# A change to a kernel

A Trainium2 kernel in Tile for eight cores. Each change is traced through the code before it is run; then its result is given, and at the end why.

## The inputs

From the reference program:

~~~python
kernel_name = 'mk_flamingo_gated_d1_seqx_r4_59e8da'
~~~

The reference program's inputs, by name, type and shape, before any split over the cores:

~~~text
x: bfloat16 [4, 512, 512]
fside_BxS2xS2_0: bfloat16 [4, 512, 512]
ctx_1024: bfloat16 [4, 512, 256]
g_xattn: bfloat16 [1]
g_ffn: bfloat16 [1]
L0_ffn_gate_w: bfloat16 [16, 512]
L0_ffn_w_gate: bfloat16 [16, 512, 352]
L0_ffn_w_up: bfloat16 [16, 512, 352]
L0_ffn_w_down: bfloat16 [16, 352, 512]
L0_ffn_ws_gate: bfloat16 [512, 704]
L0_ffn_ws_up: bfloat16 [512, 704]
L0_ffn_ws_down: bfloat16 [704, 512]
~~~

## The kernel

This version passes the check below. Parts that the changes do not touch are left out, as marked.

~~~python
import concourse.bass as bass
from concourse import mybir
from concourse.libnrt import ArmIdentity, get_dma_mask_from_physical
F32 = mybir.dt.float32
BF = mybir.dt.bfloat16
F16 = mybir.dt.float16
I32 = mybir.dt.int32
U32 = mybir.dt.uint32
ALU = mybir.AluOpType
AF = mybir.ActivationFunctionType
AX = mybir.AxisListType
E = mybir.EngineType
GROUPS = [list(range(8))]
CORES = ("core_a", "core_b", "hbm")
PAIRS = ("core_a", "core_b")
EPS = 1e-6
LN_EPS = 1e-5
MAGIC = 1536.0
BIG = 2048.0
ROWS = 2304
MCH = [(0, 128), (128, 128), (256, 96)]
SCH = [(0, 128), (128, 128), (256, 128), (384, 128), (512, 128), (640, 64)]
def input_shard_spec():
    return {
        "x": (PAIRS, "hbm", None),
        "fside_BxS2xS2_0": (PAIRS, None, None),
        "ctx_1024": (PAIRS, None, None),
        "L0_ffn_w_gate": (CORES, None, None),
        "L0_ffn_w_up": (CORES, None, None),
        "L0_ffn_w_down": (CORES, None, None),
    }
def kernel(tc, ins, outs):
    nc = tc.nc
    V, S, G, T = nc.vector, nc.scalar, nc.gpsimd, nc.tensor
# ... lines 35 to 37 left out
    def after(ins_, *events):
        for e in events:
            tc.add_manual_dep(
                ins_.ins, e.ins.name,
                mybir.DependencyInfo(mybir.DependencyClass.Sync, mybir.DependencyReason.DATA),
                reason="load order",
            )
        return ins_
# ... lines 46 to 53 left out
    ):
        def st(shape, dt=F32, name=None, pool=None, **k):
            return (pool or sp).tile(shape, dt, name=name, **k)
        def ps(shape, dt=F32):
            return pp.tile(shape, dt, name="ps", tag="ps")
        def fl(t):
            return t[:].rearrange("p a b -> p (a b)")
        pid = nc.partition_id()
        x_sb = st([128, 2, 512], BF, "x_sb", wp)
# ... lines 63 to 78 left out
        xg = nc.dram_tensor("xg", [2560, 528], BF)
        yp = nc.dram_tensor("yp", [ROWS, 512], BF)
        e255d = nc.dram_tensor("e255d", [16, 512], BF)
# ... lines 82 to 87 left out
        zero = st([128, 1056], BF, "zero", cp)
        V.memset(zero[:, 0:512], 0.0)
        lneps = st([128, 1], F32, "lneps", cp)
        V.memset(lneps[:], LN_EPS)
        warm = st([128, 1], F32, "warm", cp)
        def table(f):
            S.activation(warm[:], lneps[:], f)
# ... lines 95 to 104 left out
        V.tensor_scalar(out=id32[:], in0=iota_f[:], scalar1=col[:], scalar2=None, op0=ALU.is_equal)
        idb = st([128, 128], BF, "idb", cp)
# ... lines 107 to 109 left out
        hot = fp.tile([128, 512], F32, name="hot")
        def heat(n, cols=512):
            for _ in range(n):
                T.matmul(hot[:, 0:cols], zero[:, 0:128], zero[:, 0:cols], start=True, stop=True)
# ... lines 114 to 119 left out
        with cc_ctx as cc:
            sems = cc.sems
            def send(i, dst, src, **kind):
                return cc.remote_dma_broadcast_einops(dst, src, remote_sem=sems[i], **kind)
            def bcast(i, dst, src, **kind):
                inc = send(i, dst, src, **kind)
                return cc.wait_inc(sems[i], inc, acquire=[dst])
            def stats(src, j, mv):
                b6 = rp.tile([128, 6], F32, name="b6")
                V.bn_stats(out=b6[:], in_=src)
                V.bn_aggr(out=mv[:, j], in_=b6[:])
            def rowbc(colt, n, b=None, lo=0):
                b = b or ps([128, n, 128])
                for c in range(n):
                    T.transpose(b[:, lo + c], colt[:, lo + c:lo + c + 1].broadcast_to([128, 128]), id32[:])
                return b
# ... lines 136 to 157 left out
            def iota_part(i):
                G.tensor_scalar(out=iotaL[:, 32 * i:32 * i + 32], in0=iota_i[:, 32 * i:32 * i + 32].unsqueeze(2).broadcast_to([128, 32, 16]), scalar1=-BIG, scalar2=None, op0=ALU.add)
# ... lines 160 to 167 left out
            for j in range(2):
                stats(x_sb[:, j], j, mv)
                S.activation(sd[:, j:j + 1], mv[:, j, 1:2], AF.Sqrt, bias=lneps[:])
            pT = []
            for j in range(2):
                V.reciprocal(rs[:, j:j + 1], sd[:, j:j + 1])
                V.tensor_scalar(out=xn[:, j], in0=x_sb[:, j], scalar1=mv[:, j, 0:1], scalar2=rs[:, j:j + 1], op0=ALU.subtract, op1=ALU.mult)
                p = ps([128, 4, 128])
                for c in range(4):
                    T.transpose(p[:, c], xn[:, j, c * 128:(c + 1) * 128], id32[:])
                pT.append(p)
            heat(4)
            for c in range(2):
                S.activation(aw[:, 2 * c:2 * c + 2], w_sb[:, 2 * c:2 * c + 2], AF.Abs)
            ta = st([128, 2, 512], BF, "ta")
            V.tensor_tensor(out=ta[:, 0], in0=aw[:, 0], in1=aw[:, 1], op=ALU.max)
            V.tensor_reduce(out=amx[:, 0], in_=pT[0][:], axis=AX.X, op=ALU.max, apply_absolute_value=True)
            V.tensor_reduce(out=amx[:, 1], in_=pT[1][:], axis=AX.X, op=ALU.max, apply_absolute_value=True)
            got1 = bcast(0, amx_all[:], fl(amx), repeat="R p f -> S p R f")
            G.memset(zero[:, 512:1056], 0.0)
            iota_part(1)
            iota_part(2)
# ... lines 190 to 194 left out
            def colmax_t(t, n):
                p = ps([128, n, 128], BF)
                for c in range(n):
                    T.transpose(p[:, c], t[:, c * 128:(c + 1) * 128], idb[:])
                return p
            def colmax(p, n, name):
                m = st([128, n], F32, name + "m")
                V.tensor_reduce(out=m[:], in_=p[:], axis=AX.X, op=ALU.max, apply_absolute_value=True)
                m1 = st([128, n], F32, name + "m1")
                V.tensor_scalar(out=m1[:], in0=m[:], scalar1=EPS, scalar2=None, op0=ALU.max)
                r = st([128, n], F32, name + "r")
                V.reciprocal(r[:], m1[:])
                return r
            gwc = st([16, 512], F32, "gwc", cp)
            gsum = st([16, 1], F32, "gsum", cp)
# ... lines 210 to 212 left out
            gjunk = st([16, 512], BF, "gjunk", cp)
            S.activation(gjunk[:], gw_sb[:], AF.Copy, accum_out=gsum[:])
            pm1 = st([128, 4], F32, "pm1")
            V.tensor_reduce(out=pm1[:], in_=amx_all[:, bass.ds((pid // 2) * 2, 2)].rearrange("p r (j c) -> p c r j", c=4), axis=AX.XY, op=ALU.max)
            wr = colmax(cp_, 4, "cw")
            dwT = st([128, 2, 512], BF, "dwT")
            dp = ps([128, 2, 512], BF)
            for o in range(2):
                for c in range(4):
                    T.transpose(dp[:, o, c * 128:(c + 1) * 128], dw_sb[:, c, o * 128:(o + 1) * 128], idb[:])
            S.copy(dwT[:], dp[:])
            heat(6)
            cdm = st([128, 2], F32, "cdm")
            def cd_max(o):
                V.tensor_reduce(out=cdm[:, o:o + 1], in_=dwT[:, o], axis=AX.X, op=ALU.max, apply_absolute_value=True)
            wsg = st([128, 4, 704], BF, "wsg", wp)
            nc.sync.dma_start(out=wsg[:], in_=ins["L0_ffn_ws_gate"].rearrange("(c p) i -> p c i", p=128))
            wsu = st([128, 4, 704], BF, "wsu", wp)
            after(nc.sync.dma_start(out=wsu[:], in_=ins["L0_ffn_ws_up"].rearrange("(c p) i -> p c i", p=128)), got1)
            wg, wu, wd = [], [], []
            def load_expert(k, got=None):
                a = st([128, 4, 352], BF, f"wg{k}", wp)
                ld = nc.sync.dma_start(out=a[:], in_=ins["L0_ffn_w_gate"][k].rearrange("(c p) i -> p c i", p=128))
                if got is not None:
                    after(ld, got)
                b = st([128, 4, 352], BF, f"wu{k}", wp)
                nc.sync.dma_start(out=b[:], in_=ins["L0_ffn_w_up"][k].rearrange("(c p) i -> p c i", p=128))
                c = st([128, 3, 512], BF, f"wd{k}", wp)
                nc.sync.dma_start(out=c[:, 0:2], in_=ins["L0_ffn_w_down"][k, 0:256].rearrange("(c p) h -> p c h", p=128))
                nc.sync.dma_start(out=c[0:96, 2], in_=ins["L0_ffn_w_down"][k, 256:352])
                wg.append(a); wu.append(b); wd.append(c)
            load_expert(0)
            nc.sync.dma_start(out=xg[1024:1280].rearrange("(p j) d -> p (j d)", j=2), in_=zero[:])
            def smooth(mx, n, wr, name):
                pm = mx
                q = st([128, n], F32, name + "q")
                V.scalar_tensor_tensor(out=q[:], in0=pm[:], scalar=EPS, in1=wr[:], op0=ALU.max, op1=ALU.mult)
                s = st([128, n], F32, name + "s")
                S.activation(s[:], q[:], AF.Sqrt)
                s2 = st([128, n], F32, name + "s2")
                V.tensor_scalar(out=s2[:], in0=s[:], scalar1=EPS, scalar2=None, op0=ALU.max)
                r = st([128, n], F32, name + "r")
                V.reciprocal(r[:], s2[:])
                return s2, r
            s1, r1 = smooth(pm1, 4, wr, "sm1")
            cd_max(0)
            sb = rowbc(s1, 4)
            sb2 = rowbc(s1, 4)
            rb = rowbc(r1, 4)
            heat(6)
            sbS = st([128, 512], F32, "sbS")
            rbS = st([128, 512], F32, "rbS")
            def scales(rm, sc, inv):
                V.tensor_scalar(out=sc, in0=rm, scalar1=EPS, scalar2=1.0 / 127.0, op0=ALU.max, op1=ALU.mult)
                V.reciprocal(inv, sc)
            def rowmax(mag, row, acc, n):
                junk = rp.tile([128, n], BF, name=f"junk{n}")
                V.tensor_tensor_reduce(out=junk[:], in0=mag, in1=row, scale=1.0, scalar=0.0, op0=ALU.mult, op1=ALU.max, accum_out=acc)
            def quant(src, inv, nk, eng=None):
                q = rp.tile([128, nk * 128], F16, name=f"q{nk}{eng is V}")
                if eng is V:
                    V.tensor_scalar(out=q[:], in0=src, scalar1=inv, scalar2=MAGIC, op0=ALU.mult, op1=ALU.add)
                else:
                    S.activation(q[:], src, AF.Copy, scale=inv, bias=MAGIC)
                p = ps([128, nk, 128], F16)
                for k in range(nk):
                    T.transpose(p[:, k], q[:, k * 128:(k + 1) * 128], id16[:])
                return p
            def evac(eng, dst, p):
                if eng is S:
                    S.activation(dst, p[:], AF.Copy, bias=-MAGIC)
                else:
                    V.tensor_scalar(out=dst, in0=p[:], scalar1=-MAGIC, scalar2=None, op0=ALU.add)
            ws = st([128, 2, 512], F32, "ws")
            xs = st([128, 2, 512], F32, "xs")
# ... lines 288 to 299 left out
            def mine(t, i):
                return t[:, bass.ds(par + 2 * i, 1)].rearrange("p o d -> p (o d)")
            def w_max(i):
                rowmax(mine(aw, i), fl(sb), w1_(wm, i), 512)
            def x_max(j):
                rowmax(ax[:, j], fl(rb), w1_(xm, j), 512)
            def sc_(rm, sc):
                V.tensor_scalar(out=sc, in0=rm, scalar1=EPS, scalar2=1.0 / 127.0, op0=ALU.max, op1=ALU.mult)
            S.copy(sbS[:], fl(sb2))
# ... lines 309 to 322 left out
            p0 = quant(ws[:, 0], w1_(winv, 0), 4)
            heat(1)
            p1 = quant(ws[:, 1], w1_(winv, 1), 4)
            heat(2)
            evac(S, wqs(0), p0)
            V.reciprocal(xinv[:], xsc[:])
            evac(S, wqs(1), p1)
            for arm in tc.SwitchCoreId([E.Pool], n=128):
                me = arm.logical % 8
                to = ArmIdentity(phys[arm.logical - me + (me ^ 1)], n=128).pa
                mask = get_dma_mask_from_physical(arm.pa.phys, to.phys)
                back = get_dma_mask_from_physical(to.phys, arm.pa.phys)
                cc.remote_dma(wq[:, 1], wq[:, 0], remote_sem=sems[4], pid=to.pnc, routing_id=to.rid, dma_engine_mask=mask)
                gotp = cc.wait_inc(sems[4], bin(back).count("1"), acquire=[wq[:, 1]])
            xscb_p = rowbc(xsc, 2)
            xscb = st([128, 256], F32, "xscb")
            px1 = quant(xs[:, 1], w1_(xinv, 1), 4, V)
            heat(1)
            px0 = quant(xs[:, 0], w1_(xinv, 0), 4)
            heat(1)
            S.copy(xscb[:], fl(xscb_p))
            table(AF.Silu)
            tg = st([128, 2], F32, "tg", cp)
            S.activation(tg[:], gx_sb[:], AF.Tanh)
            evac(V, xq(1), px1)
            evac(V, xq(0), px0)
            cd_max(1)
            cdm1 = st([128, 2], F32, "cdm1")
            V.tensor_scalar(out=cdm1[:], in0=cdm[:], scalar1=EPS, scalar2=None, op0=ALU.max)
            dr = st([128, 2], F32, "dr")
            V.reciprocal(dr[:], cdm1[:])
            iota_part(3)
            G.tensor_scalar(out=gmean[:], in0=gsum[:], scalar1=1.0 / 512.0, scalar2=None, op0=ALU.mult)
            G.tensor_scalar(out=gwc[:], in0=gw_sb[:], scalar1=gmean[:], scalar2=None, op0=ALU.subtract)
            aT = st([128, 2, 256], F32, "aT")
            ama = st([128, 3], F32, "ama")
            hs = st([128, 2, 2, 256], F32, "hs")
            sg = st([128, 2, 256], F32, "sg")
            hp = {}
            for i in range(2):
                for o in range(2):
                    hp[o, i] = ps([128, 256])
                    for k in range(4):
                        T.matmul(hp[o, i][:], ints_of(o)[:, k, i * 128:(i + 1) * 128], xqT[:, k], start=(k == 0), stop=(k == 3))
            def hid(o, i):
                V.scalar_tensor_tensor(out=hs[:, o, i], in0=hp[o, i][:], scalar=w1_(scales_of(o), i), in1=xscb[:], op0=ALU.mult, op1=ALU.mult)
                if i == 0:
                    S.activation(sg[:, o], hs[:, o, 0], AF.Silu)
            def unit(o):
                V.tensor_tensor(out=aT[:, o], in0=sg[:, o], in1=hs[:, o, 1], op=ALU.mult)
            def unit_max(o):
                V.tensor_reduce(out=ama[:, o:o + 1], in_=aT[:, o], axis=AX.X, op=ALU.max, apply_absolute_value=True)
            hid(0, 0)
            hid(1, 0)
            hid(0, 1)
            unit(0)
            hid(1, 1)
            unit(1)
            unit_max(0)
            S.copy(ama[:, 2:3], ama[:, 0:1])
            unit_max(1)
            pg = ps([128, 4, 16])
            for c in range(4):
                T.transpose(pg[:, c], gwc[:, c * 128:(c + 1) * 128], id32[0:16, 0:16])
            got2 = bcast(1, ama_all[:], ama[:], repeat="R p f -> S p R f")
            xT = xs[:, 0].bitcast(BF).rearrange("p (j c q) -> p j c q", j=2, c=4)
            pxT = ps([128, 2, 4, 128], BF)
            for j in range(2):
                for c in range(4):
                    T.transpose(pxT[:, j, c], x_sb[:, j, c * 128:(c + 1) * 128], idb[:])
            table(AF.Sqrt)
            S.copy(gwT[:], pg[:])
            S.copy(xT, pxT[:])
            tmp3 = st([128, 4, 16], F32, "tmp3")
            def split3(eng, src, pieces, n):
                t = tmp3[:, 0:n]
                eng.tensor_copy(pieces[:, :, 0], src[:])
                eng.tensor_tensor(out=t, in0=src[:], in1=pieces[:, :, 0], op=ALU.subtract)
                eng.tensor_copy(pieces[:, :, 1], t)
                eng.tensor_tensor(out=pieces[:, :, 2], in0=t, in1=pieces[:, :, 1], op=ALU.subtract)
            def sum3(out_, p):
                V.tensor_reduce(out=out_[:], in_=p[:].rearrange("p a s e -> p a e s"), axis=AX.X, op=ALU.add)
            gw3 = st([128, 4, 3, 16], BF, "gw3")
            split3(G, gwT, gw3, 4)
            lgx_p = ps([128, 2, 3, 16])
            heat(11)
            fl2 = st([128, 2], F32, "fl2")
            V.scalar_tensor_tensor(out=fl2[:], in0=ama[:, 0:2], scalar=EPS, in1=dr[:], op0=ALU.max, op1=ALU.mult)
            V.tensor_scalar(out=fl2[:], in0=fl2[:], scalar1=EPS * EPS, scalar2=None, op0=ALU.max)
            load_expert(1, gotp)
            wsd = st([128, 6, 512], BF, "wsd", wp)
            after(nc.sync.dma_start(out=wsd[:, 0:5], in_=ins["L0_ffn_ws_down"][0:640].rearrange("(c p) h -> p c h", p=128)), got2)
            nc.sync.dma_start(out=wsd[0:64, 5], in_=ins["L0_ffn_ws_down"][640:704])
            yz = yp[:, :].rearrange("(q p j) d -> p q (j d)", p=128, j=2)
            def zero_rows(q0, q1):
                return nc.sync.dma_start(out=yz[:, q0:q1], in_=zero[:, 0:1024].unsqueeze(1).broadcast_to([128, q1 - q0, 1024]))
            zero_rows(0, 5)
            pair = (pid // 2) * 2 + (pid + 1) % 2
            q3 = st([128, 2], F32, "q3")
            V.tensor_tensor(out=q3[:], in0=ama_all[:, bass.ds(pair, 1), 1:3].rearrange("p o c -> p (o c)"), in1=dr[:], op=ALU.mult)
            V.tensor_tensor(out=q3[:], in0=q3[:], in1=fl2[:], op=ALU.max)
            s3 = st([128, 2], F32, "s3")
            S.activation(s3[:], q3[:], AF.Sqrt)
            r3 = st([128, 2], F32, "r3")
            V.reciprocal(r3[:], s3[:])
            asT = st([128, 2, 256], F32, "asT")
            dm = st([128, 4], F32, "dm")
            am = st([128, 2], F32, "am")
            dsc = st([128, 4], F32, "dsc")
            dinv = st([128, 4], F32, "dinv")
            asc = st([128, 2], F32, "asc")
            ainv = st([128, 2], F32, "ainv")
            dst = st([128, 4], F32, "dst")
            dqT = st([128, 2, 512], BF, "dqT")
            aqT = st([128, 2, 256], BF, "aqT")
            def ds_mul(eng, o, half):
                cs = slice(256 * half, 256 * half + 256)
                if eng is S:
                    S.activation(ws[:, o, cs], dwT[:, o, cs], AF.Copy, scale=s3[:, o:o + 1])
                else:
                    V.tensor_scalar(out=ws[:, o, cs], in0=dwT[:, o, cs], scalar1=s3[:, o:o + 1], scalar2=None, op0=ALU.mult)
            def rows(src, b):
                p = ps([128, 2, 256])
                for c in range(2):
                    for o in range(2):
                        T.transpose(p[:, c, o * 128:(o + 1) * 128], src[:, o, 256 * b + c * 128:256 * b + c * 128 + 128], id32[:])
                return p
            qd = st([128, 4, 256], F16, "qd")
            qb = ws[:, 0].bitcast(BF).rearrange("p (a b) -> p a b", a=4)
            def quant_pair(p, inv, dst_, engs, ev, at=None):
                q = [rp.tile([128, 256], F16, name=f"qd{engs[c] is V}")[:] if at is None else qd[:, at + c] for c in range(2)]
                t = ps([128, 2, 256], F16)
                for c in range(2):
                    src = p[c][:] if isinstance(p, list) else p[:, c]
                    if engs[c] is V:
                        V.tensor_scalar(out=q[c], in0=src, scalar1=w1_(inv, c), scalar2=MAGIC, op0=ALU.mult, op1=ALU.add)
                    else:
                        S.activation(q[c], src, AF.Copy, scale=w1_(inv, c), bias=MAGIC)
                    for k in range(2):
                        T.transpose(t[:, k, c * 128:(c + 1) * 128], q[c][:, k * 128:(k + 1) * 128], id16[:])
                    heat(1, 256)
                return t
            def ints(c):
                V.tensor_scalar(out=qb[:, c], in0=qd[:, c], scalar1=-MAGIC, scalar2=None, op0=ALU.add)
            def row_max(p, m):
                V.tensor_reduce(out=m, in_=p[:], axis=AX.X, op=ALU.max, apply_absolute_value=True)
            ds_mul(S, 0, 0)
            ds_mul(V, 1, 0)
# ... lines 471 to 475 left out
            pd1 = rows(ws, 1)
            pa_ = [ps([128, 256]) for j in range(2)]
            for j in range(2):
                for o in range(2):
                    T.transpose(pa_[j][:, o * 128:(o + 1) * 128], asT[:, o, j * 128:(j + 1) * 128], id32[:])
            heat(1)
            for j in range(2):
                for c in range(4):
                    T.matmul(lgx_p[:, j].rearrange("p s e -> p (s e)"), xT[:, j, c], gw3[:, c].rearrange("p s e -> p (s e)"), start=(c == 0), stop=(c == 3))
            lgx = st([128, 2, 16], F32, "lgx")
            row_max(pd0, dm[:, 0:2])
            row_max(pd1, dm[:, 2:4])
            sc_(dm[:, 0:2], dsc[:, 0:2])
            sc_(dm[:, 2:4], dsc[:, 2:4])
            V.reciprocal(dinv[:, 0:2], dsc[:, 0:2])
            V.reciprocal(dinv[:, 2:4], dsc[:, 2:4])
            G.tensor_scalar(out=dst[:], in0=dsc[:], scalar1=tg[:, 0:1], scalar2=None, op0=ALU.mult)
            for j in range(2):
                row_max(pa_[j], am[:, j:j + 1])
            dscb_p = rowbc(dst, 4)
            dscb = st([128, 512], F32, "dscb")
            te0 = quant_pair(pd0, dinv[:, 0:2], dqT[:, :, 0:256], (S, S), V, 0)
            te1 = quant_pair(pd1, dinv[:, 2:4], dqT[:, :, 256:512], (S, S), V, 2)
            sum3(lgx, lgx_p)
            sc_(am[:], asc[:])
            ints(0)
            V.reciprocal(ainv[:], asc[:])
            ints(1)
            ta_ = quant_pair(pa_, ainv, aqT[:], (S, V), V)
            S.copy(dscb[:], fl(dscb_p))
            evac(V, dqT[:, :, 0:256], te0)
            ints(2)
            ints(3)
            gs_ = st([128, 4, 16], F32, "gs_")
            gs3 = st([128, 4, 3, 16], BF, "gs3")
            gp = ps([128, 2, 3, 16])
            gq = st([128, 2, 16], F32, "gq")
            gq3 = st([128, 2, 3, 16], BF, "gq3")
            G.tensor_tensor(out=gs_[:], in0=gwT[:], in1=dst[:].unsqueeze(2).broadcast_to([128, 4, 16]), op=ALU.mult)
            split3(G, gs_, gs3, 4)
            for k in range(2):
                for c in range(4):
                    T.matmul(gp[:, k].rearrange("p s e -> p (s e)"), qb[:, c, k * 128:(k + 1) * 128], gs3[:, c].rearrange("p s e -> p (s e)"), start=(c == 0), stop=(c == 3))
            evac(V, dqT[:, :, 256:512], te1)
            evac(V, aqT[:], ta_)
            sum3(gq, gp)
            split3(V, gq, gq3, 2)
            x1 = st([128, 2, 512], F32, "x1")
            m8 = st([128, 2, 8], F32, "m8")
            i8 = st([128, 2, 8], U32, "i8")
            mv2 = st([128, 2, 2], F32, "mv2")
            sd2 = st([128, 2], F32, "sd2")
            rs2 = st([128, 2], F32, "rs2")
            nb = st([128, 2], F32, "nb")
            nrs = st([128, 2], F32, "nrs")
            xb = st([128, 2, 512], BF, "xb")
            t1 = st([128, 2, 512], F32, "t1")
            yp_ = []
            for j in range(2):
                y = ps([128, 512])
                for k in range(2):
                    T.matmul(y[:], aqT[:, k, j * 128:(j + 1) * 128], dqT[:, k], start=(k == 0), stop=(k == 1))
                yp_.append(y)
            hiT = st([128, 4, 256], BF, "hiT")
            o12 = st([128, 2, 2, 16], F32, "o12")
            own = st([128, 2, 16], F16, "own")
            lg = st([128, 2, 16], F32, "lg")
            b6 = st([128, 6], F32, "b6x")
            S.activation(t1[:, 1], yp_[1][:], AF.Copy, scale=asc[:, 1:2])
            G.tensor_tensor(out=t1[:, 1], in0=t1[:, 1], in1=dscb[:], op=ALU.mult)
            V.scalar_tensor_tensor(out=t1[:, 0], in0=yp_[0][:], scalar=asc[:, 0:1], in1=dscb[:], op0=ALU.mult, op1=ALU.mult)
            lg2 = ps([128, 2, 3, 16])
            for j in range(2):
                for k in range(2):
                    T.matmul(lg2[:, j].rearrange("p s e -> p (s e)"), aqT[:, k, j * 128:(j + 1) * 128], gq3[:, k].rearrange("p s e -> p (s e)"), start=(k == 0), stop=(k == 1))
            heat(6)
            sum3(lg, lg2)
            for j in range(2):
                V.scalar_tensor_tensor(out=lg[:, j], in0=lg[:, j], scalar=asc[:, j:j + 1], in1=lgx[:, j], op0=ALU.mult, op1=ALU.add)
            V.tensor_tensor(out=x1[:, 0], in0=t1[:, 0], in1=x_sb[:, 0], op=ALU.add)
            for j in range(2):
                V.max(out=m8[:, j], in_=lg[:, j])
            V.bn_stats(out=b6[:], in_=x1[:, 0])
            for j in range(2):
                V.max_index(out=i8[:, j], in_max=m8[:, j], in_values=lg[:, j])
            V.bn_aggr(out=mv2[:, 0], in_=b6[:])
            for e in range(2):
                V.tensor_tensor(out=o12[:, e], in0=iota_f[:, 0:16].unsqueeze(1).broadcast_to([128, 2, 16]), in1=i8[:, :, e:e + 1].broadcast_to([128, 2, 16]), op=ALU.is_equal)
            V.tensor_tensor(out=own[:], in0=o12[:, 0], in1=o12[:, 1], op=ALU.add)
            bcast(2, m_all[:], fl(own), repeat="R p f -> S p R f")
            heat(6)
            z = st([128, 2], F32, "z")
            e2 = st([128, 2, 2], F32, "e2")
            def gather_x(j):
                return send(3, xg[1280 * j:1280 * j + 1024, 0:512].rearrange("(r p) d -> r p d", r=8), xb[:, j], repeat="R p f -> S R p f", local_sem=sems[14])
            S.activation(sd2[:, 0:1], mv2[:, 0, 1:2], AF.Sqrt, bias=lneps[:])
            V.reciprocal(rs2[:, 0:1], sd2[:, 0:1])
            V.tensor_scalar(out=xb[:, 0], in0=x1[:, 0], scalar1=mv2[:, 0, 0:1], scalar2=rs2[:, 0:1], op0=ALU.subtract, op1=ALU.mult)
            inc = gather_x(0)
            V.tensor_tensor(out=x1[:, 1], in0=t1[:, 1], in1=x_sb[:, 1], op=ALU.add)
            V.bn_stats(out=b6[:], in_=x1[:, 1])
            Mk = st([128, 2, 16], F16, "Mk")
            Mkf = fl(Mk)
            cnt = st([32, 1], F16, "cnt")
            ge = st([128, 2, 16], F32, "ge")
            lo = st([128, 2, 16], F16, "lo")
            heat(5)
            R = st([128, 2, 16, 2], F16, "R")
            L = st([128, 2, 128, 16], F16, "L")
            idx = st([128, 2, 2], U32, "idx")
            row = st([128, 2, 2], U32, "row")
            spare = st([128, 2, 2], F32, "spare")
            xe = st([128, 2, 2, 528], BF, "xe")
            V.bn_aggr(out=mv2[:, 1], in_=b6[:])
            S.activation(sd2[:, 1:2], mv2[:, 1, 1:2], AF.Sqrt, bias=lneps[:])
            V.tensor_copy(Mk[:].rearrange("p k (r j) -> p k r j", j=2),
                          m_all[:].rearrange("p r (j e) -> p r j e", j=2)[:, :, :, bass.ds(pid * 2, 2)].rearrange("p r j k -> p k r j"))
            pcnt = ps([32, 1])
            T.matmul(pcnt[:], Mkf, ones[:, 0:1], start=True, stop=True)
            pos = ps([128, 2, 16])
            T.matmul(fl(pos), utri[:], Mkf, start=True, stop=False)
            T.matmul(fl(pos), nbig[:], Mkf, start=False, stop=False)
            table(AF.Exp)
            V.reciprocal(rs2[:, 1:2], sd2[:, 1:2])
            V.tensor_copy(cnt[:], pcnt[:])
            T.matmul(fl(pos), cnt[:].broadcast_to([32, 128]), ut32[:], start=False, stop=True)
            V.tensor_scalar(out=xb[:, 1], in0=x1[:, 1], scalar1=mv2[:, 1, 0:1], scalar2=rs2[:, 1:2], op0=ALU.subtract, op1=ALU.mult)
            inc += gather_x(1)
            heat(2)
            pxb = []
            for j in range(2):
                p = ps([128, 4, 128], BF)
                for c in range(4):
                    T.transpose(p[:, c], xb[:, j, c * 128:(c + 1) * 128], idb[:])
                pxb.append(p)
                heat(1)
            V.tensor_scalar(out=nrs[:], in0=rs2[:], scalar1=-1.0, scalar2=None, op0=ALU.mult)
            V.tensor_scalar(out=ge[:], in0=pos[:], scalar1=128.0 - BIG, scalar2=None, op0=ALU.is_ge)
            V.tensor_tensor(out=nb[:], in0=m8[:, :, 0], in1=nrs[:], op=ALU.mult)
            V.scalar_tensor_tensor(out=lo[:], in0=ge[:], scalar=-128.0, in1=pos[:], op0=ALU.mult, op1=ALU.add)
            G.tensor_tensor(out=R[:, :, :, 1], in0=vc[:].unsqueeze(1).broadcast_to([128, 2, 16]), in1=ge[:], op=ALU.mult)
            G.tensor_tensor(out=R[:, :, :, 0], in0=vc[:].unsqueeze(1).broadcast_to([128, 2, 16]), in1=R[:, :, :, 1], op=ALU.subtract)
            for j in range(2):
                ex = rp.tile([128, 16], F32, name="ex")
                S.activation(ex[:], lg[:, j], AF.Exp, bias=nb[:, j:j + 1], scale=rs2[:, j:j + 1], accum_out=z[:, j:j + 1])
                S.activation(e2[:, j], m8[:, j, 0:2], AF.Exp, bias=nb[:, j:j + 1], scale=rs2[:, j:j + 1])
            for j in range(2):
                S.copy(hiT[:, :, j * 128:(j + 1) * 128], pxb[j][:])
            table(AF.Silu)
            pi = [ps([128, 32, 2]) for k in range(2)]
            def slots(k, i):
                V.tensor_tensor(out=L[:, k, :, i:i + 8], in0=iotaL[:, :, i:i + 8], in1=lo[:, k, i:i + 8].unsqueeze(1).broadcast_to([128, 128, 8]), op=ALU.is_equal)
            last_gather = [None]
            def locate(k):
                for i in range(16):
                    T.matmul(pi[k][:], L[:, k, :, i], R[:, k, i].unsqueeze(1).broadcast_to([128, 32, 2]), start=(i == 0), stop=(i == 15))
            def index(k):
                V.tensor_scalar(out=idx[:, k], in0=pi[k][:, 0], scalar1=1024.0, scalar2=None, op0=ALU.add)
            def gather(k):
                for hh in range(2):
                    last_gather[0] = G.indirect_dma_start(out=xe[:, k, hh], out_offset=None, in_=xg[:, :],
                                         in_offset=bass.IndirectOffsetOnAxis(ap=idx[:, k, hh:hh + 1], axis=0))
            aS = st([128, 6, 256], BF, "aS")
            def up_mm(wt, xT, o, n):
                p = ps([128, 256])
                for k in range(4):
                    T.matmul(p[0:n], wt[:, k, o:o + n], xT[:, k], start=(k == 0), stop=(k == 3))
                return p
            def up_act(dst, pgt, put, n):
                gs = rp.tile([128, 256], F32, name="gs")
                S.activation(gs[0:n], pgt[0:n], AF.Silu)
                V.tensor_tensor(out=dst, in0=gs[0:n], in1=put[0:n], op=ALU.mult)
            def up_piece(wt_g, wt_u, xT, dst, o, n):
                up_act(dst, up_mm(wt_g, xT, o, n), up_mm(wt_u, xT, o, n), n)
            def shared(m):
                o, n = SCH[m]
                up_piece(wsg, wsu, hiT, aS[0:n, m], o, n)
            slots(0, 0)
            slots(0, 8)
            locate(0)
            rz = st([128, 2], F32, "rz")
            V.reciprocal(rz[:], z[:])
            ew = st([128, 2, 2], F32, "ew")
            w12 = st([128, 2, 2, 16], F32, "w12")
            wown = st([128, 2, 16], F16, "wown")
            V.tensor_tensor(out=ew[:], in0=e2[:], in1=rz[:].unsqueeze(2).broadcast_to([128, 2, 2]), op=ALU.mult)
            for e in range(2):
                V.tensor_tensor(out=w12[:, e], in0=o12[:, e], in1=ew[:, :, e:e + 1].broadcast_to([128, 2, 16]), op=ALU.mult)
            V.tensor_tensor(out=wown[:], in0=w12[:, 0], in1=w12[:, 1], op=ALU.add)
            slots(1, 0)
            sg0 = up_mm(wsg, hiT, 0, 128)
            index(0)
            slots(1, 8)
            su0 = up_mm(wsu, hiT, 0, 128)
            locate(1)
            inc += send(3, xg[:, 512:528].rearrange("(j q) d -> j q d", j=2)[:, 0:1024].rearrange("j (r p) d -> r p j d", r=8), wown[:].bitcast(BF), repeat="R p j f -> S R p j f")
            cc.wait_inc(sems[3], inc, acquire=[xg[:, :]])
            gather(0)
            index(1)
# ... lines 675 to 684 left out
            def turn(k, hh, eng):
                p = ps([128, 4, 128], BF)
                for c in range(4):
                    T.transpose(p[:, c], xe[:, k, hh, c * 128:(c + 1) * 128], idb[:])
                if eng is S:
                    S.copy(xeT[:, k, :, hh * 128:(hh + 1) * 128], p[:])
                else:
                    V.tensor_copy(xeT[:, k, :, hh * 128:(hh + 1) * 128], p[:])
            def slot_w(k):
                V.tensor_copy(wsl[:, k], xe[:, k, :, bass.ds(pid * 2 + 512 + k, 1)].bitcast(F16))
            def gate_up(k, m):
                o, n = MCH[m]
                up_piece(wg[k], wu[k], xeT[:, k], aE[0:n, k, m], o, n)
            def down_e(k, hh):
                p = ps([128, 512])
                for m, (o, n) in enumerate(MCH):
                    T.matmul(p[:], aE[0:n, k, m, hh * 128:(hh + 1) * 128], wd[k][0:n, m], start=(m == 0), stop=(m == 2))
                if hh:
                    S.activation(eo[:, k, 1], p[:], AF.Copy, scale=wsl[:, k, 1:2])
                else:
                    V.tensor_scalar(out=eo[:, k, 0], in0=p[:], scalar1=wsl[:, k, 0:1], scalar2=None, op0=ALU.mult)
                return p
            def scatter(k):
                prev = None
                for hh in (1, 0):
                    sc = G.indirect_dma_start(out=yp[:, :], out_offset=bass.IndirectOffsetOnAxis(ap=row[:, k, hh:hh + 1], axis=0),
                                              in_=eo[:, k, hh], in_offset=None, **({"compute_op": ALU.add} if k == 1 else {}))
                    if prev is not None:
                        tc.declare_no_dep(sc.ins, prev.ins, reason="rows of one expert are distinct")
                    prev = sc
            def half_mm(p, wt, o, n, hh):
                t = slice(hh * 128, hh * 128 + 128)
                for k in range(4):
                    T.matmul(p[0:n, t], wt[:, k, o:o + n], xeT[:, 0, k, t], start=(k == 0), stop=(k == 3))
# ... lines 719 to 774 left out
            def exchange(q):
                j, h = quarters[q]
                return send(6 + q, parts[q][:], yp[1280 * j:1280 * j + 1024, 256 * h:256 * h + 256], rearrange="R (S p) f -> S p R f", local_sem=sems[14])
            inc6 = [exchange(q) for q in range(3)] + [None]
            cc.wait_inc(sems[5], inc5, acquire=[e255d[:, :]])
            e255s = st([16, 512], BF, "e255s")
            nc.sync.dma_start(out=e255s[:], in_=e255d[:, :])
            fin = [ps([128, 256]) for q in range(4)]
            def down(q):
                j, h = quarters[q]
                cs = slice(256 * h, 256 * h + 256)
                for m, (o, n) in enumerate(SCH):
                    T.matmul(fin[q][:], aS[0:n, m, j * 128:(j + 1) * 128], wsd[0:n, m, cs], start=(m == 0), stop=False)
            def late(q):
                j, h = quarters[q]
                T.matmul(fin[q][:], wvT[:, j], e255s[:, 256 * h:256 * h + 256], start=False, stop=False)
            down(0)
            pv = ps([16, 2, 128], BF)
            for j in range(2):
                T.transpose(pv[:, j], wvb[:, j], idb[:])
# ... lines 795 to 799 left out
            def combine(q):
                j, h = quarters[q]
                cc.wait_inc(sems[6 + q], inc6[q], acquire=[parts[q][:]])
                for r in range(8):
                    T.matmul(fin[q][:], idb[:], parts[q][:, r], start=False, stop=(r == 7))
                V.scalar_tensor_tensor(out=fin_all[q][:, 0], in0=fin[q][:], scalar=tg[:, 1:2], in1=x1[:, j, 256 * h:256 * h + 256], op0=ALU.mult, op1=ALU.add)
            def deliver(qs, then=None):
                for arm in tc.SwitchCoreId([E.Pool, E.SP], n=128):
                    me = arm.logical % 8
                    base = arm.logical - me
                    dst0 = ArmIdentity(phys[base], n=128).pa
                    if then is not None and not me:
                        inc6[then] = exchange(then)
                    for q in qs:
                        j, h = quarters[q]
                        if me:
                            mask = get_dma_mask_from_physical(arm.pa.phys, dst0.phys)
                            cc.remote_dma(fin_all[q][:, me], fin_all[q][:, 0], remote_sem=sems[10 + q], pid=dst0.pnc, routing_id=dst0.rid, dma_engine_mask=mask)
                        else:
                            tot = sum(bin(get_dma_mask_from_physical(ArmIdentity(phys[base + i], n=128).pa.phys, arm.pa.phys)).count("1") for i in range(1, 8))
                            cc.wait_inc(sems[10 + q], tot, acquire=[fin_all[q][:]])
                            nc.sync.dma_start(out=out[:].rearrange("b (r j p) d -> j p (b r) d", r=2, j=2)[j, :, :, 256 * h:256 * h + 256], in_=fin_all[q][:])
                    if then is not None and me:
                        inc6[then] = exchange(then)
            combine(0)
            deliver([0], then=3)
            combine(1)
            down(3)
            late(3)
            combine(2)
            combine(3)
            deliver([1, 2, 3])
            cc.wait_inc(sems[14], 6 * G.remote_dma_broadcast_local_sem_inc, acquire_for_writing=[yp[:, :], xb[:]], block_collective=True)
~~~

## The check

Each version is built for the chip and then run in the instruction-level simulator with its race detector on. The run must end, and the outputs must be finite and agree with the reference within bounds. A version can fail by a data race, a semaphore race, a deadlock, NaN or inf, wrong values, a read of memory that it has not written, or a refusal by the build. The simulator fills memory that was never written with NaN and refuses most reads of bytes that still belong to an earlier tile. Tile gives a tile its slot at its first write; tiles of one tag take their slots in the order in which the code first writes them, while other ready work may be reordered; a deadlock over slots is found when the kernel is built.

## Change 1, to the kernel above

~~~diff
--- before.py
+++ after.py
@@ -226,9 +226,11 @@
             def cd_max(o):
                 V.tensor_reduce(out=cdm[:, o:o + 1], in_=dwT[:, o], axis=AX.X, op=ALU.max, apply_absolute_value=True)
             wsg = st([128, 4, 704], BF, "wsg", wp)
-            nc.sync.dma_start(out=wsg[:], in_=ins["L0_ffn_ws_gate"].rearrange("(c p) i -> p c i", p=128))
+            sg_in = ins["L0_ffn_ws_gate"].rearrange("(c p) i -> p c i", p=128)
+            nc.sync.dma_start(out=wsg[:, 0:2], in_=sg_in[:, 0:2])
+            after(nc.sync.dma_start(out=wsg[:, 2:4], in_=sg_in[:, 2:4]), got1)
             wsu = st([128, 4, 704], BF, "wsu", wp)
-            after(nc.sync.dma_start(out=wsu[:], in_=ins["L0_ffn_ws_up"].rearrange("(c p) i -> p c i", p=128)), got1)
+            nc.sync.dma_start(out=wsu[:], in_=ins["L0_ffn_ws_up"].rearrange("(c p) i -> p c i", p=128))
             wg, wu, wd = [], [], []
             def load_expert(k, got=None):
                 a = st([128, 4, 352], BF, f"wg{k}", wp)
@@ -242,7 +244,6 @@
                 nc.sync.dma_start(out=c[0:96, 2], in_=ins["L0_ffn_w_down"][k, 256:352])
                 wg.append(a); wu.append(b); wd.append(c)
             load_expert(0)
-            nc.sync.dma_start(out=xg[1024:1280].rearrange("(p j) d -> p (j d)", j=2), in_=zero[:])
             def smooth(mx, n, wr, name):
                 pm = mx
                 q = st([128, n], F32, name + "q")
@@ -379,7 +380,7 @@
             hid(1, 1)
             unit(1)
             unit_max(0)
-            S.copy(ama[:, 2:3], ama[:, 0:1])
+            G.tensor_copy(ama[:, 2:3], ama[:, 0:1])
             unit_max(1)
             pg = ps([128, 4, 16])
             for c in range(4):
@@ -413,6 +414,7 @@
             wsd = st([128, 6, 512], BF, "wsd", wp)
             after(nc.sync.dma_start(out=wsd[:, 0:5], in_=ins["L0_ffn_ws_down"][0:640].rearrange("(c p) h -> p c h", p=128)), got2)
             nc.sync.dma_start(out=wsd[0:64, 5], in_=ins["L0_ffn_ws_down"][640:704])
+            nc.sync.dma_start(out=xg[1024:1280].rearrange("(p j) d -> p (j d)", j=2), in_=zero[:])
             yz = yp[:, :].rearrange("(q p j) d -> p q (j d)", p=128, j=2)
             def zero_rows(q0, q1):
                 return nc.sync.dma_start(out=yz[:, q0:q1], in_=zero[:, 0:1024].unsqueeze(1).broadcast_to([128, q1 - q0, 1024]))
@@ -496,16 +498,16 @@
             dscb = st([128, 512], F32, "dscb")
             te0 = quant_pair(pd0, dinv[:, 0:2], dqT[:, :, 0:256], (S, S), V, 0)
             te1 = quant_pair(pd1, dinv[:, 2:4], dqT[:, :, 256:512], (S, S), V, 2)
+            sc_(am[:], asc[:])
             sum3(lgx, lgx_p)
-            sc_(am[:], asc[:])
+            V.reciprocal(ainv[:], asc[:])
             ints(0)
-            V.reciprocal(ainv[:], asc[:])
+            ta_ = quant_pair(pa_, ainv, aqT[:], (S, V), V)
             ints(1)
-            ta_ = quant_pair(pa_, ainv, aqT[:], (S, V), V)
-            S.copy(dscb[:], fl(dscb_p))
-            evac(V, dqT[:, :, 0:256], te0)
             ints(2)
             ints(3)
+            evac(S, dqT[:, :, 0:256], te0)
+            S.copy(dscb[:], fl(dscb_p))
             gs_ = st([128, 4, 16], F32, "gs_")
             gs3 = st([128, 4, 3, 16], BF, "gs3")
             gp = ps([128, 2, 3, 16])
@@ -549,31 +551,37 @@
                 for k in range(2):
                     T.matmul(lg2[:, j].rearrange("p s e -> p (s e)"), aqT[:, k, j * 128:(j + 1) * 128], gq3[:, k].rearrange("p s e -> p (s e)"), start=(k == 0), stop=(k == 1))
             heat(6)
+            V.tensor_tensor(out=x1[:, 0], in0=t1[:, 0], in1=x_sb[:, 0], op=ALU.add)
             sum3(lg, lg2)
-            for j in range(2):
-                V.scalar_tensor_tensor(out=lg[:, j], in0=lg[:, j], scalar=asc[:, j:j + 1], in1=lgx[:, j], op0=ALU.mult, op1=ALU.add)
-            V.tensor_tensor(out=x1[:, 0], in0=t1[:, 0], in1=x_sb[:, 0], op=ALU.add)
+            V.bn_stats(out=b6[:], in_=x1[:, 0])
+            V.scalar_tensor_tensor(out=lg[:, 0], in0=lg[:, 0], scalar=asc[:, 0:1], in1=lgx[:, 0], op0=ALU.mult, op1=ALU.add)
+            V.bn_aggr(out=mv2[:, 0], in_=b6[:])
+            V.scalar_tensor_tensor(out=lg[:, 1], in0=lg[:, 1], scalar=asc[:, 1:2], in1=lgx[:, 1], op0=ALU.mult, op1=ALU.add)
             for j in range(2):
                 V.max(out=m8[:, j], in_=lg[:, j])
-            V.bn_stats(out=b6[:], in_=x1[:, 0])
+            G.tensor_tensor(out=x1[:, 1], in0=t1[:, 1], in1=x_sb[:, 1], op=ALU.add)
+            heat(6)
+            z = st([128, 2], F32, "z")
+            e2 = st([128, 2, 2], F32, "e2")
+            def gather_x(j, lo=0, hi=512):
+                return send(3, xg[1280 * j:1280 * j + 1024, lo:hi].rearrange("(r p) d -> r p d", r=8), xb[:, j, lo:hi], repeat="R p f -> S R p f", local_sem=sems[14])
+            S.activation(sd2[:, 0:1], mv2[:, 0, 1:2], AF.Sqrt, bias=lneps[:])
+            V.reciprocal(rs2[:, 0:1], sd2[:, 0:1])
+            V.tensor_scalar(out=xb[:, 0], in0=x1[:, 0], scalar1=mv2[:, 0, 0:1], scalar2=rs2[:, 0:1], op0=ALU.subtract, op1=ALU.mult)
+            inc = gather_x(0, 0, 256)
             for j in range(2):
                 V.max_index(out=i8[:, j], in_max=m8[:, j], in_values=lg[:, j])
-            V.bn_aggr(out=mv2[:, 0], in_=b6[:])
             for e in range(2):
                 V.tensor_tensor(out=o12[:, e], in0=iota_f[:, 0:16].unsqueeze(1).broadcast_to([128, 2, 16]), in1=i8[:, :, e:e + 1].broadcast_to([128, 2, 16]), op=ALU.is_equal)
             V.tensor_tensor(out=own[:], in0=o12[:, 0], in1=o12[:, 1], op=ALU.add)
             bcast(2, m_all[:], fl(own), repeat="R p f -> S p R f")
-            heat(6)
-            z = st([128, 2], F32, "z")
-            e2 = st([128, 2, 2], F32, "e2")
-            def gather_x(j):
-                return send(3, xg[1280 * j:1280 * j + 1024, 0:512].rearrange("(r p) d -> r p d", r=8), xb[:, j], repeat="R p f -> S R p f", local_sem=sems[14])
-            S.activation(sd2[:, 0:1], mv2[:, 0, 1:2], AF.Sqrt, bias=lneps[:])
-            V.reciprocal(rs2[:, 0:1], sd2[:, 0:1])
-            V.tensor_scalar(out=xb[:, 0], in0=x1[:, 0], scalar1=mv2[:, 0, 0:1], scalar2=rs2[:, 0:1], op0=ALU.subtract, op1=ALU.mult)
-            inc = gather_x(0)
-            V.tensor_tensor(out=x1[:, 1], in0=t1[:, 1], in1=x_sb[:, 1], op=ALU.add)
-            V.bn_stats(out=b6[:], in_=x1[:, 1])
+            inc += gather_x(0, 256, 512)
+            sum1 = st([128, 2], F32, "sum1")
+            nmean = st([128, 1], F32, "nmean")
+            S.activation(t1[:, 1], x1[:, 1], AF.Copy, accum_out=sum1[:, 0:1])
+            S.activation(nmean[:], sum1[:, 0:1], AF.Copy, scale=-1.0 / 512.0)
+            S.activation(t1[:, 1], x1[:, 1], AF.Square, bias=nmean[:], accum_out=sum1[:, 1:2])
+            S.activation(sd2[:, 1:2], sum1[:, 1:2], AF.Sqrt, bias=lneps[:], scale=1.0 / 512.0)
             Mk = st([128, 2, 16], F16, "Mk")
             Mkf = fl(Mk)
             cnt = st([32, 1], F16, "cnt")
@@ -586,8 +594,19 @@
             row = st([128, 2, 2], U32, "row")
             spare = st([128, 2, 2], F32, "spare")
             xe = st([128, 2, 2, 528], BF, "xe")
-            V.bn_aggr(out=mv2[:, 1], in_=b6[:])
-            S.activation(sd2[:, 1:2], mv2[:, 1, 1:2], AF.Sqrt, bias=lneps[:])
+            table(AF.Exp)
+            V.reciprocal(rs2[:, 1:2], sd2[:, 1:2])
+            V.tensor_scalar(out=xb[:, 1], in0=x1[:, 1], scalar1=nmean[:], scalar2=rs2[:, 1:2], op0=ALU.add, op1=ALU.mult)
+            inc += gather_x(1)
+            heat(2)
+            pxb = []
+            for j in range(2):
+                p = ps([128, 4, 128], BF)
+                for c in range(4):
+                    T.transpose(p[:, c], xb[:, j, c * 128:(c + 1) * 128], idb[:])
+                pxb.append(p)
+                heat(1)
+            V.tensor_scalar(out=nrs[:], in0=rs2[:], scalar1=-1.0, scalar2=None, op0=ALU.mult)
             V.tensor_copy(Mk[:].rearrange("p k (r j) -> p k r j", j=2),
                           m_all[:].rearrange("p r (j e) -> p r j e", j=2)[:, :, :, bass.ds(pid * 2, 2)].rearrange("p r j k -> p k r j"))
             pcnt = ps([32, 1])
@@ -595,23 +614,10 @@
             pos = ps([128, 2, 16])
             T.matmul(fl(pos), utri[:], Mkf, start=True, stop=False)
             T.matmul(fl(pos), nbig[:], Mkf, start=False, stop=False)
-            table(AF.Exp)
-            V.reciprocal(rs2[:, 1:2], sd2[:, 1:2])
+            V.tensor_tensor(out=nb[:], in0=m8[:, :, 0], in1=nrs[:], op=ALU.mult)
             V.tensor_copy(cnt[:], pcnt[:])
             T.matmul(fl(pos), cnt[:].broadcast_to([32, 128]), ut32[:], start=False, stop=True)
-            V.tensor_scalar(out=xb[:, 1], in0=x1[:, 1], scalar1=mv2[:, 1, 0:1], scalar2=rs2[:, 1:2], op0=ALU.subtract, op1=ALU.mult)
-            inc += gather_x(1)
-            heat(2)
-            pxb = []
-            for j in range(2):
-                p = ps([128, 4, 128], BF)
-                for c in range(4):
-                    T.transpose(p[:, c], xb[:, j, c * 128:(c + 1) * 128], idb[:])
-                pxb.append(p)
-                heat(1)
-            V.tensor_scalar(out=nrs[:], in0=rs2[:], scalar1=-1.0, scalar2=None, op0=ALU.mult)
             V.tensor_scalar(out=ge[:], in0=pos[:], scalar1=128.0 - BIG, scalar2=None, op0=ALU.is_ge)
-            V.tensor_tensor(out=nb[:], in0=m8[:, :, 0], in1=nrs[:], op=ALU.mult)
             V.scalar_tensor_tensor(out=lo[:], in0=ge[:], scalar=-128.0, in1=pos[:], op0=ALU.mult, op1=ALU.add)
             G.tensor_tensor(out=R[:, :, :, 1], in0=vc[:].unsqueeze(1).broadcast_to([128, 2, 16]), in1=ge[:], op=ALU.mult)
             G.tensor_tensor(out=R[:, :, :, 0], in0=vc[:].unsqueeze(1).broadcast_to([128, 2, 16]), in1=R[:, :, :, 1], op=ALU.subtract)
~~~

### Trace

1. Hunks in order.
 - wsg's load is split into `wsg[:, 0:2]` and `wsg[:, 2:4]`; the second half and not wsu now waits for `got1`.
 - The zero store to `xg[1024:1280]` moves from after `load_expert(0)` to after the `wsd` loads.
 - `ama[:, 2:3]` is copied by GpSimd instead of ScalarE.
 - `sc_(am...)`, `ainv` and `ta_` move earlier; te0 is evacuated by ScalarE, before the `dscb` copy.
 - The x1 row-0 work moves ahead of the logits; x1 row 1 is added on GpSimd.
 - `gather_x` gains `lo, hi` and is called as (0, 0, 256), (0, 256, 512) and (1); the first call stands before `bcast(2, ...)`.
 - Row-1 statistics come from ScalarE through new tiles `sum1` and `nmean`.
 - `pxb`, `nrs` and `nb` move before or among `pcnt` and `pos` (tag "ps").

2. Weights. `sg_in` has shape [128, 4, 704]; `0:2` and `2:4` cover all four chunks of wsg once. `up_mm` reads `wt[:, k, o:o + n]` for k = 0..3, so both loads precede the reads through tile dependencies. wsu loses only an ordering hint; it is still one full write before its first read. This closes.

3. Zero store. Does any gather read rows 1024..1279 before they are written? `index` adds 1024.0 and `gather` reads `in_=xg[:, :]`. The store is issued far earlier in the code, and the part `zero[:, 512:1056]` of its source was filled by `G.memset` after `got1`. The store covers 256 rows of 528 columns. The remote rows are `1280*j : 1280*j + 1024`, that is 0..1023 and 1280..2303, so the regions are disjoint. Closed by the gather's dependency on the whole of xg.

4. `G.tensor_copy(ama[:, 2:3], ama[:, 0:1])`: both operands are SBUF fp32, so the Trainium skill's ban on GpSimd touching PSUM does not apply. It follows `unit_max(0)` and precedes `bcast(1, ...)`, which reads all three columns. Ordered by the tile dependencies.

5. Down-quantisation. `ainv` is computed from `asc`, which `sc_(am[:], asc[:])` writes first; `am` came from the row_max loop. `ta_` reads pa_ and `ainv`. The "ps" first writes remain te0, te1, ta_, gp. Both versions hold te0 until after ta_ is written, so no new slot wait arises. ScalarE's order is now quant te0, quant te1, quant ta_ c = 0, evac te0, copy dscb_p; every input is produced without waiting on a later ScalarE item. `evac(S, ...)` subtracts MAGIC with an immediate bias, and reads F16 PSUM into BF SBUF. No cycle appears.

6. x1 row 1 on GpSimd: t1[:, 1], x_sb[:, 1] and x1[:, 1] are SBUF. Then ScalarE writes `t1[:, 1]` as scratch, after the add read it; the write-after-read is on a tracked tile, and no printed line reads t1[:, 1] afterwards.

7. Are the new statistics the same number? `sum1[:, 0]` is the sum over 512, `nmean` is -sum/512, and Square with `bias=nmean[:]` accumulates the squared deviations. `Sqrt` with scale 1/512 and bias LN_EPS gives sqrt(var + eps), as bn_aggr's variance did. `xb[:, 1]` is (x1 + nmean) * rs2. Each new column is written before its read. `mv2[:, 1]` is no longer written, and no printed line reads it; any reader in the left-out lines cannot be checked. Values agree.

8. PSUM order of the routing block. Earlier: pcnt, pos, pxb0, pxb1, then pi. Now: pxb0, pxb1, pcnt, pos, then pi. pxb is released by `S.copy(hiT...)`, which follows the Exp activations; these need `nb`, `lg`, `rs2` and m8, none of which comes from pcnt or pos. The same four tiles take slots as before, in another order. No deadlock is found.

9. `sems[3]`. `inc = gather_x(0, 0, 256)`, then `inc +=` for (0, 256, 512), for (1), and for the wown send: four sends, all summed before `cc.wait_inc(sems[3], inc, ...)`. Destinations are columns 0:256, 256:512, row block j = 1, and columns 512:528, which are disjoint. The receive count adapts to the split.

10. `sems[14]`. Which sends raise it? `gather_x` carries `local_sem=sems[14]`, and so does `exchange`. The wown send has no local_sem. Before: gather_x(0) and gather_x(1) make 2; `exchange(q) for q in range(3)` makes 3; `exchange(then)` with then=3 is issued once per core, in one of the two places according to `me`. Total 6, which matches the constant in `6 * G.remote_dma_broadcast_local_sem_inc`.
 After: gather_x is called three times, so 3 + 3 + 1 = 7 sends. The closing line is not in the diff: `cc.wait_inc(sems[14], 6 * G.remote_dma_broadcast_local_sem_inc, acquire_for_writing=[yp[:, :], xb[:]], block_collective=True)`.

11. What does that mean on the machine? Write u for one send's increment. The semaphore ends at 7u while the wait passes at 6u. Any six of the seven completions can meet it: for example all but exchange(3), whose read of yp may still be in flight, or all but one half of gather_x(0). The Trainium skill says DMAs finish independently and that two in flight on one semaphore can fill each other's count. No other wait on sems[14] takes the seventh u in the printed lines. Receipt on sems[3] is of writes into this core, so it does not order this core's own send completions against sems[14]. The splitting of the row does not halve the increment: the constant is per send and takes no size. The acquire of yp and xb is thus claimed by an ambiguous set of increments.

12. Weighing. Steps 2 to 9 leave no fault in data, values, operands or slots. Step 10 gives a count mismatch that every schedule carries: 7u raised against a wait for 6u. It is not a hang, since the threshold is reached, and not wrong values, since outputs do not depend on that final wait. The forecast is a semaphore race on sems[14].

Verdict before the run: it fails with a semaphore race (chance of passing: 5 in 100).

### Result

The version failed with a semaphore race.

~~~text
concourse.bass_interp.WorkerRaceCondition: Worker process crashed during simulation: 1 (exit code 1)
Worker 1 raised bass_rust.SemaphoreRace: Pool (I-4783) waits for semaphore $115 collective_14_88 >= 96, which can be met by Pool (I-945) (incremented it to 16), Pool (I-953) (incremented it to 32), Pool (I-978) (incremented it to 48), Pool (I-1349) (incremented it to 64), Pool (I-1350) (incremented it to 80), Pool (I-1351) (incremented it to 96) and also by Pool (I-953) (incremented it to 32), Pool (I-978) (incremented it to 48), Pool (I-1349) (incremented it to 64), Pool (I-1350) (incremented it to 80), Pool (I-1351) (incremented it to 96), Pool (I-1403) (incremented it to 112): on hardware t [cut]
~~~

## Trying a fix

Steps 10 and 11 found it. In the message, `collective_14_88` is `sems[14]`, the threshold 96 is six sends of 16, and Pool (I-1403) lifts it to 112, the seventh. The message is cut after "on hardware t". The closing wait must count 7.

~~~diff
--- before.py
+++ after.py
@@ -836,3 +836,3 @@
             combine(3)
             deliver([1, 2, 3])
-            cc.wait_inc(sems[14], 6 * G.remote_dma_broadcast_local_sem_inc, acquire_for_writing=[yp[:, :], xb[:]], block_collective=True)
+            cc.wait_inc(sems[14], 7 * G.remote_dma_broadcast_local_sem_inc, acquire_for_writing=[yp[:, :], xb[:]], block_collective=True)
~~~

Three `gather_x` sends, three `exchange` sends and the one of `deliver` raise `sems[14]` to 7 * 16 = 112, so a wait for 112 needs every completion and leaves no choice among them. The patch adds no tile and no send. The remaining risk is a second fault hidden by the first one, such as the order of the `sems[3]` sends around `bcast(2, ...)`, or values from the new row-1 statistics; the trace found none there. Chance of passing: 85 in 100.

The patched version passed the check.

The pass confirms that seven sends of 16 raise `sems[14]` and that a wait for all seven leaves no choice; it does not prove each hunk alone, and the patched version was not run on a chip. The patch cures the fault and gives up nothing of the change: both halves of row 0 stay separate sends. Summing the local increments beside `inc`, up to the same seven, should also do (not run).

## Why change 1 failed

The deciding rule, which the message applies, is that an increment that a wait did not count, and that can stand in for one it counted, must be ordered after the wait or after the increments that the wait counted. Nothing orders the seven local completions in that way, so one set of six can stand in for another. The Trainium skill's DMA page agrees: transfers in flight on one semaphore finish independently and can fill each other's count. Before the change, two gathers and four exchanges made exactly the six that the constant names.

On a chip the wait could pass with one send still reading `xb` or `yp`, but it is the last printed line and no printed write to either buffer follows it (not run).

The trace in hindsight. The forecast was right, by the true cause. Step 10 decided it by its count of sends, and step 11 turned the count into a race. The result settles step 11's point that halving a row does not halve the increment, and step 10's count, which could not see whether left-out lines raise `sems[14]`. The patched version's pass also supports the closures in steps 5, 8 and 9 in the simulator. Step 7's remark on readers of `mv2[:, 1]` rested on left-out lines. No second fault showed.

To carry over. When a change splits one send into several, recount every semaphore the send raises, the local one as well as the remote one, and compare it with the total of each wait on it, above all where that total is a written constant rather than an accumulated `inc`.
